# A change to a kernel

A Trainium2 kernel in raw Bass. Each change is traced through the code before it is run; then its result is given, and at the end why.

## The inputs

The reference program's inputs, by name, type and shape:

~~~text
L0_attn_x: float32 [8, 512, 256]
L0_attn_Wq: float32 [256, 256]
L0_attn_Wk: float32 [256, 256]
L0_attn_Wv: float32 [256, 256]
L0_attn_Wb: float32 [256, 4]
L0_attn_conv_q: float32 [256, 1, 4]
L0_attn_conv_k: float32 [256, 1, 4]
L0_attn_conv_v: float32 [256, 1, 4]
L0_attn_g: float32 [64]
L0_attn_Wo: float32 [256, 256]
L0_ffn_centroids: float32 [8, 256]
L0_ffn_ln_g: float32 [8, 256]
L0_ffn_ln_b: float32 [8, 256]
L0_ffn_w1: float32 [8, 256, 1024]
L0_ffn_b1: float32 [8, 1024]
L0_ffn_w2: float32 [8, 1024, 256]
L0_ffn_b2: float32 [8, 256]
~~~

## The kernel

This version passes the check below. Parts that the changes do not touch are left out, as marked.

~~~python
import concourse.bass as bass
from concourse import mybir
from contextlib import ExitStack
P = 128
D = 256
B, L = 8, 512
T = B * L
NT = T // P
TB = L // P
NH, HD = 4, 64
C = 64
NC = L // C
KS = 4
# ... lines 14 to 16 left out
EPS = 1e-5
LEVELS = [2, 4, 8, 16, 32]
NL = len(LEVELS)
CORR = B
# ... lines 21 to 27 left out
for _n, _w in (("ident", P), ("ones", P), ("head_ones", P),
               ("head_cols", 2), ("neg_upper", P), ("first_merge", P),
               ("merge", NL * P), ("minus_2i", P), ("tril_rows", B * CORR), ("earlier", P),
# ... lines 31 to 37 left out
for _n, _w in (("taps", 6 * KS), ("ln_g", E * 2), ("ln_b", E * 2), ("b1", E * FC), ("g", 1), ("cw", 2 * (E + NH))):
# ... lines 39 to 41 left out
def block_kernel(nc, x, con, ids, prm, wqkv, wo, w1, w2, b2, out):
# ... lines 43 to 45 left out
    with ctx:
        def sb(name, shape, dt=fp32):
            return ctx.enter_context(nc.sbuf_tensor(name, shape, dt))
        def sem(name):
            return ctx.enter_context(nc.semaphore(name))
# ... lines 51 to 56 left out
        def w1_of(slot, k, h):
            return W[:, bass.ds(slot * WE + (k * F + h * 512), 512)]
        def w2_of(slot, c):
            return W[:, bass.ds(slot * WE + (2 * F + c * D), D)]
# ... lines 61 to 67 left out
        def con_(name, lo=0, n=None):
            a, w = CON[name]
            return CO[:, a + lo:a + lo + (w if n is None else n)]
        def prm_(name, lo=0, n=None):
            a, w = PRM[name]
# ... lines 73 to 78 stand in the diff
        RS = sb("RS", [P, 4, NT])
        AB = sb("AB", [P, NT, E + NH])
        MX = sb("MX", [P, NT])
        ALPHA = sb("ALPHA", [P, NT])
        BETA = sb("BETA", [P, NT, NH])
# ... lines 84 to 87 left out
        XT = sb("XT", [P, 2, L])
        QKV = sb("QKV", [P, 6, L])
        KK = sb("KK", [P, TB, 3 * D])
        KTT = sb("KTT", [P, 4, L])
        RAW = [sb(f"RAW{i}", [P, KS - 1 + L]) for i in range(2)]
        SQ = sb("SQ", [P, 2, L])
# ... lines 94 to 100 stand in the diff
        KWU = sb("KWU", [P, 4, NC])
        KEEP = sb("KEEP", [P, 2, NC])
        SD = sb("SD", [P, 2, NC + 1])
# ... lines 104 to 116 stand in the diff
        HT = sb("HT", [P, FC, P])
        YO = sb("YO", [P, D])
        CUR = [sb(f"CUR{i}", [P, 1], i32) for i in range(2)]
        YT = [H[:, :, :].rearrange("p a b -> p (a b)").rearrange("p (t d) -> p t d", d=D),
              HT[:, :, :].rearrange("p a b -> p (a b)").rearrange("p (t d) -> p t d", d=D)]
        RT = [v[:, a, o:o + 256] for v in (Y2, YS) for a in range(2) for o in (0, 256)]
        RB = SQ[:, :, :].rearrange("p a b -> p (a b)")
        RSM = sb("RSM", [P, 3, E])
        SCR = sb("SCR", [P, 2, NT])
        PS = [ctx.enter_context(nc.psum_tensor(f"PS{i}", [P, 512], fp32)) for i in range(8)]
# ... lines 127 to 138 left out
        s_xt_stored = [sem(f"xt_stored{i}") for i in range(2)]
# ... lines 140 to 168 left out
        s_gates_ready = sem("gates_ready")
# ... lines 170 to 172 left out
        s_h_ps = sem("h_ps")
        s_xgt_ready = sem("xgt_ready")
        s_ht_ps = sem("ht_ps")
        s_y_ps = sem("y_ps")
        s_ht_dve = sem("ht_dve")
# ... lines 178 to 184 stand in the diff
        s_wu_done = sem("wu_done")
        s_t1_done = sem("t1_done")
        s_t1_read = sem("t1_read")
        s_kwu_ready = sem("kwu_ready")
        s_a_done = sem("a_done")
        s_a_masked = sem("a_masked")
        s_lt_ready = sem("lt_ready")
        s_xt_init = sem("xt_init")
        s_q8_k = sem("q8_k")
        s_q8_r = sem("q8_r")
        s_q8_kr = sem("q8_kr")
        s_lv1_done = sem("lv1_done")
# ... lines 197 to 203 stand in the diff
        s_pp_ready = sem("pp_ready")
        s_wu_read = sem("wu_read")
        s_keep_ready = sem("keep_ready")
        s_scan_ready = sem("scan_ready")
# ... lines 208 to 213 stand in the diff
        s_yn_r = sem("yn_r")
        s_o_ready = sem("o_ready")
        s_proj_done = sem("proj_done")
        s_ksq_ready = sem("ksq_ready")
        s_rstd_ln = sem("rstd_ln")
        s_aff_done = sem("aff_done")
# ... lines 220 to 228 stand in the diff
        s_x_init = sem("x_init")
        s_xy_ready = sem("xy_ready")
        s_lv2_done = sem("lv2_done")
        s_yn_done = sem("yn_done")
        s_yn_ln = sem("yn_ln")
        block = ctx.enter_context(nc.Block())
        rows = "(t p) d -> p t d"
        def chunks(ap, k=NC):
            return ap.rearrange("p h (n c) -> p h n c", n=k)
        def cols(v, half, s):
            return v.rearrange("p (n c) -> p n c", c=2 * s)[:, :, half * s:half * s + s]
        def is_block(j):
            return not isinstance(j, int) or 0 <= j < NBLK
        def parts_of(b):
            first, last = (isinstance(b, int) and b == n for n in (0, B - 1))
            js = [SETS * b + (FIRST_SETS - 1 - SETS + r) for r in range(SETS)]
            if first:
# ... lines 246 to 249 left out
            lo, hi = (FIRST_SLOT if first else 0), (SUM_SLOT - 3 if last else SLOTS)
# ... lines 251 to 258 left out
        def _(sp):
            sp.dma_start(CO[:, :], con).then_inc(s_ld_con, 16)
            for g in range(B):
                sp.dma_start(XX[:, g * TB:(g + 1) * TB, :],
                             x[g * L:(g + 1) * L, :].rearrange(rows, p=P)).then_inc(s_ld_x[g], 16)
# ... lines 264 to 274 left out
            def store_norms(i, h):
                sp.wait_ge(s_xn2_ready, 2 * i + h + 1)
                sp.sem_inc(s_wait_carrier, 1)
                sp.dma_start(ffn_rows[bass.ds((2 * i + h) * L, L), :].rearrange(rows, p=P),
# ... lines 279 to 281 left out
                for k in range(2):
                    sp.dma_start(xn_cols[k, :, bass.ds((2 * i + h) * L, L)], XTA[h][:, k, :]
                                 ).then_inc(s_xt_stored[h], 16)
# ... lines 285 to 313 left out
            def fetch(g):
                if g >= 2:
                    sp.wait_ge(s_out_stored[g % 2], 16 * (g // 2))
                sp.dma_start(YT[g % 2], expert_rows[g * L:(g + 1) * L, :].rearrange(rows, p=P)
# ... lines 318 to 320 left out
            for g in range(B):
                sp.wait_ge(s_summed, g + 1)
                sp.dma_start(out[g * L:(g + 1) * L, :].rearrange(rows, p=P), YT[g % 2]
# ... lines 324 to 329 left out
        def _(pool):
            for i in range(2):
                last = pool.memset(RAW[i][:, 0:KS - 1], 0.0)
# ... lines 333 to 335 left out
            def residual(i, h):
# ... lines 337 to 340 left out
                v = XX[:, bass.ds((2 * i + h) * TB, TB), :]
# ... lines 342 to 347 left out
            for t in range(NT):
                pool.indirect_dma_start(out=slot_token,
                                        out_offset=bass.IndirectOffsetOnAxis(ap=SLOT[:, t:t + 1], axis=0),
                                        in_=IDS[:, t:t + 1], in_offset=None).then_inc(s_slot_scattered, 16)
            def rows_of(j):
                pool.wait_ge(s_rows_in, 16 * j)
                pool.sem_inc(s_wait_carrier, 1)
                pool.tensor_copy(CUR[0][:, :], IDX[:, bass.ds(j, 1)]).then_inc(s_idx_cur[0], 1)
# ... lines 356 to 359 left out
                pool.indirect_dma_start(out=XG[:, :], out_offset=None, in_=ffn_rows,
                                        in_offset=bass.IndirectOffsetOnAxis(ap=CUR[0][:, 0:1], axis=0),
                                        bounds_check=T - 1, oob_is_err=False).then_inc(s_rows_in, 16)
            def put(j):
                pool.wait_ge(s_y_out, 16 * j)
                pool.sem_inc(s_wait_carrier, 1)
                pool.tensor_copy(CUR[1][:, :], IDX[:, bass.ds(j, 1)]).then_inc(s_idx_cur[1], 1)
# ... lines 367 to 370 left out
                pool.indirect_dma_start(out=expert_rows,
                                        out_offset=bass.IndirectOffsetOnAxis(ap=CUR[1][:, 0:1], axis=0),
# ... lines 373 to 390 left out
        def _(dve):
# ... lines 392 to 396 left out
            def tile_of(g, t):
                return XX[:, bass.ds(g * TB + t, 1), :].rearrange("p a d -> p (a d)")
# ... lines 399 to 408 left out
            def normalise(i, h):
# ... lines 410 to 412 left out
                for n in range(2):
                    ins = dve.scalar_tensor_tensor(RS[:, 2 + n, bass.ds(g * TB, TB)],
                                                   MV[h][:, :, 0], -1.0,
                                                   RS[:, n, bass.ds(g * TB, TB)], ALU.mult, ALU.mult)
                ins.then_inc(s_shift, 1)
                dve.wait_ge(s_shift, g + 1)
                if not (isinstance(i, int) and i == 0):
                    dve.wait_ge(s_xn_t, g - 1)
                    dve.wait_ge(s_xx_ready, g - 1)
                for t in range(TB):
                    ins = dve.tensor_scalar(XN[h][:, t, :], tile_of(g, t), RS[:, 0, bass.ds(g * TB + t, 1)],
                                            RS[:, 2, bass.ds(g * TB + t, 1)], ALU.mult, ALU.add)
# ... lines 425 to 446 left out
            rank8 = con_("rank8").unsqueeze(1).to_broadcast([P, NT, E])
            chain(dve.tensor_tensor(te[1], te[0], rank8, ALU.mult))
# ... lines 449 to 453 left out
            dve.reciprocal(ALPHA[:, :], ALPHA[:, :]).then_inc(s_gates_ready, 1)
            chain(dve.tensor_scalar(BETA[:, :, :], BETA[:, :, :], 1.0, None, ALU.add))
            dve.reciprocal(BETA[:, :, :], BETA[:, :, :]).then_inc(s_gates_ready, 1)
            dve.wait_ge(s_counts, 1)
            chain(dve.tensor_copy(et[3], PS[7][:, 0:256].rearrange("p (t e) -> p e t", e=E)))
            chain(dve.tensor_tensor_scan(RT[4], con_("not_first"), RT[3], 0.0, ALU.mult, ALU.add))
            total = et[4][:, :, NT - 1:NT]
            chain(dve.tensor_tensor(et[5], total.to_broadcast([P, E, NT]),
                                    con_("thresholds").rearrange("p (e k) -> p e k", e=E), ALU.is_gt))
            chain(dve.tensor_reduce(RSM[:, 0, :], et[5], AX, ALU.add))
            chain(dve.tensor_tensor_scan(RSM[:, 1, :], ones[:, 0:E], RSM[:, 0, :], 0.0, ALU.mult, ALU.add))
            chain(dve.tensor_tensor(RSM[:, 2, :], RSM[:, 1, :], RSM[:, 0, :], ALU.subtract))
            chain(dve.tensor_scalar(RSM[:, 2, :], RSM[:, 2, :], float(P), None, ALU.mult))
# ... lines 467 to 470 left out
            chain(dve.tensor_tensor(te[7], te[6], te[2], ALU.mult))
# ... lines 472 to 476 left out
            chain(dve.tensor_tensor(jb, con_("block_ids").rearrange("p (j e) -> p j e", e=E),
# ... lines 478 to 481 left out
            chain(dve.tensor_scalar(e3, eb, float(RING), float(-RING), ALU.is_ge, ALU.mult))
            chain(dve.tensor_scalar(e6, eb, float(2 * RING), float(-RING), ALU.is_ge, ALU.mult))
# ... lines 484 to 487 left out
            for k in range(2):
                dve.tensor_scalar(WOG[:, k, :], WOG[:, k, :], prm_("g"), None, ALU.mult).then_inc(s_wog_ready, 1)
            dve.sem_inc(s_finished, 1)
            def combine(g):
                dve.wait_ge(s_yt_in[g % 2], 16 * (g // 2) + 16)
                dve.wait_ge(s_base_ready, 2 * g + 2)
                for t in range(TB):
                    n = g * TB + t
                    ins = dve.scalar_tensor_tensor(YT[g % 2][:, t, :], YT[g % 2][:, t, :], ALPHA[:, n:n + 1],
                                                   XX[:, n, :], ALU.mult, ALU.add)
                ins.then_inc(s_summed, 1)
            def expert(j):
                return dve.value_load(EB[0:1, 0, bass.ds(j, 1)], min_val=0, max_val=E - 1)
            def rows_in(j):
# ... lines 502 to 504 left out
                for k in range(2):
                    ins = dve.tensor_scalar(XGT[:, k, :], PS[6][:, k * P:(k + 1) * P],
                                            PR[:, bass.ds(e * 2 + (PRM["ln_g"][0] + k), 1)],
                                            PR[:, bass.ds(e * 2 + (PRM["ln_b"][0] + k), 1)], ALU.mult, ALU.add)
                ins.then_inc(s_xgt_ready, 1)
            def relu(j):
# ... lines 511 to 513 left out
                for c in range(4, FC):
                    ins = dve.tensor_scalar(HT[:, c, :], PS[6][:, (c - 4) * P:(c - 3) * P],
                                            PR[:, bass.ds(e * FC + (PRM["b1"][0] + c), 1)], 0.0, ALU.add, ALU.max)
                ins.then_inc(s_ht_dve, 1)
            def finish(j):
# ... lines 519 to 521 left out
                dve.tensor_tensor(YO[:, :], PS[7][:, 0:D], B2[:, bass.ds(e, 1), :].rearrange("p a d -> p (a d)"),
                                  ALU.add).then_inc(s_finished, 1)
            def part(todo):
                for j, n in next(todo):
                    if n == 0 and is_block(j + 1):
                        rows_in(j + 1)
                    elif n == 1 and is_block(j - 1):
                        finish(j - 1)
                    elif n == 4 and is_block(j):
                        relu(j)
                    elif n == 6:
                        combine(j)
            def tap(f, m, j):
                if j == 0:
# ... lines 536 to 560 stand in the diff
                if first:
                    dve.wait_ge(s_xx_ready, B)
                    for h in range(2):
                        dve.wait_ge(s_xn2_stored[h], 16 * (B // 2))
                for p in range(2):
                    for t in (2 * p, 2 * p + 1):
                        dve.wait_ge(s_t1_done, 4 * b + t + 1)
                        ps = PS[(1, 3)[t % 2]]
                        kk = KK[:, t, 0:2 * D].rearrange("p (a h d) -> p a h d", a=2, h=NH)
                        for a in range(2):
                            dve.tensor_tensor(kk[:, a], ps[:, 0:D].rearrange("p (h d) -> p h d", h=NH),
                                              CF[:, t, a, :].unsqueeze(2).to_broadcast([P, NH, HD]), ALU.mult)
                        dve.tensor_tensor(KK[:, t, 2 * D:3 * D].rearrange("p (h d) -> p h d", h=NH),
                                          ps[:, D:2 * D].rearrange("p (h d) -> p h d", h=NH),
                                          BETA[:, bass.ds(b * TB + t, 1), :].rearrange("p a h -> p (a h)")
                                          .unsqueeze(2).to_broadcast([P, NH, HD]), ALU.mult
                                          ).then_inc(s_t1_read, 1)
                    for _ in range(4):
# ... lines 579 to 585 stand in the diff
                dve.wait_ge(s_a_masked, b + 1)
                dve.tensor_tensor(lt, lt, ident.unsqueeze(1).to_broadcast([P, TB, P]), ALU.add
                                  ).then_inc(s_lt_ready, 1)
                dve.wait_ge(s_lt_ready, b + 1)
                dve.tensor_tensor(XY[:, 1, :].rearrange("p (t c) -> p t c", c=P), lt,
                                  con_("first_merge").unsqueeze(1).to_broadcast([P, TB, P]), ALU.mult
                                  ).then_inc(s_xt_init, 1)
                for h in range(2):
                    ins = dve.tensor_tensor(Q8[1][:, h], q8[h], k8[h], ALU.mult)
                ins.then_inc(s_q8_k, 1)
                dve.wait_ge(s_q8_r, b + 1)
                dve.wait_ge(s_q8_k, b + 1)
                dve.tensor_tensor(Q8[1][:, :, :, :], Q8[1][:, :, :, :], Q8[2][:, :, :, :], ALU.mult
# ... lines 599 to 601 left out
                for l, s in enumerate(LEVELS):
                    dve.wait_ge(s_lv1_done, NL * b + l + 1)
                    dve.tensor_tensor(WV[:, :].rearrange("p (t c) -> p t c", c=P),
                                      PS[2][:, :].rearrange("p (t c) -> p t c", c=P),
                                      con_("merge", l * P, P).unsqueeze(1).to_broadcast([P, TB, P]), ALU.mult
                                      ).then_inc(s_lv1_read, 1)
                    part(todo)
                    if l == 1:
                        dve.wait_ge(s_a8_done, b + 1)
                        dve.tensor_tensor(A8[:, :, :], PS[3][:, 0:64].rearrange("p (n c) -> p n c", c=CORR),
                                          con_("tril_rows").rearrange("p (b c) -> p b c", b=B)
                                          [:, bass.ds(b, 1), :].to_broadcast([P, NC, CORR]), ALU.mult
                                          ).then_inc(s_a8_masked, 1)
                        dve.wait_ge(s_a8_masked, b + 1)
                        dve.wait_ge(s_q8_n, b + 1)
# ... lines 617 to 625 stand in the diff
                                         XY[:, 1, :].rearrange("p (t c) -> p t c", c=P), 3.0,
# ... lines 627 to 632 stand in the diff
                    if t or not first:
                        dve.wait_ge(s_kwu_ready, 4 * b + t - 1)
                    pp = PP[:, t % 2]
                    for a in range(2):
                        ins = dve.tensor_tensor(pp[:, 2 * a:2 * a + 2, :],
                                                ps[:, a * D:(a + 1) * D].rearrange("p (h c) -> p h c", h=2),
                                                KTT[:, 0:2, t * P:(t + 1) * P], ALU.mult)
                    ins.then_inc(s_pp_ready, 1)
                    dve.tensor_copy(WU8[:, :, 2 * t:2 * t + 2, :],
                                    ps.rearrange("p (c n k) -> p c n k", c=4, n=2)[:, :, :, 0:CORR]
# ... lines 643 to 648 left out
                dve.tensor_scalar(KEEP[:, :, :], KWU[:, 0:2, :], -1.0, 1.0, ALU.mult, ALU.add
                                  ).then_inc(s_keep_ready, 1)
                dve.wait_ge(s_keep_ready, b + 1)
                if first:
                    dve.wait_ge(s_sd_zero, 1)
                for h in range(2):
                    ins = dve.tensor_tensor_scan(SD[:, h, 1:NC + 1], KEEP[:, h, :], KWU[:, 2 + h, :], 0.0,
                                                 ALU.mult, ALU.add)
# ... lines 657 to 659 left out
                for h in range(2):
                    ins = dve.tensor_tensor(chunks(Y2[:, :, :])[:, h], chunks(QKV[:, 4:6, :])[:, h],
                                            SD[:, h, 0:NC].unsqueeze(2).to_broadcast([P, NC, C]), ALU.mult)
                ins.then_inc(s_y_ready, 1)
                sd8 = SD[:, :, 0:NC].unsqueeze(3).to_broadcast([P, 2, NC, CORR])
                dve.wait_ge(s_wu_read, 4 * b + 4)
                dve.tensor_tensor(Q8[5][:, :, :, :], WU8[:, 0:2], sd8, ALU.mult).then_inc(s_u8_b, 1)
                dve.wait_ge(s_u8_b, 3 * b + 1)
                dve.tensor_tensor(Q8[5][:, :, :, :], WU8[:, 2:4], Q8[5][:, :, :, :], ALU.subtract
                                  ).then_inc(s_u8_b, 1)
                dve.wait_ge(s_u8_b, 3 * b + 2)
                dve.wait_ge(s_u8_a, b + 1)
                dve.tensor_tensor(Q8[5][:, :, :, :], Q8[5][:, :, :, :], Q8[4][:, :, :, :], ALU.mult
# ... lines 673 to 675 left out
                y8 = chunks(Y2[:, :, :])
                for h in range(2):
                    ins = dve.tensor_tensor(y8[:, h, :, 0:CORR], y8[:, h, :, 0:CORR], Q8[5][:, h], ALU.add)
                ins.then_inc(s_y_fixed, 1)
                part(todo)
                part(todo)
                dve.wait_ge(s_ysq_ready, b + 1)
# ... lines 683 to 698 stand in the diff
                    dve.wait_ge(s_wo_done, 2 * b + u + 1)
                    v = XX[:, bass.ds(b * TB + 2 * u, 2), :]
                    dve.tensor_tensor(v, PS[(1, 3)[u]][:, :].rearrange("p (t d) -> p t d", t=2), v, ALU.add
                                      ).then_inc(s_base_ready, 1)
            dve.wait_ge(s_pads_zeroed, 1)
# ... lines 704 to 709 stand in the diff
            with dve.Fori(1, B - 2) as b:
                back(b, True)
            back(B - 2, True)
            back(B - 1, False)
            combine(B - 1)
        @block.scalar
        def _(act):
            log_exp = "natural_log_exp_and_others"
            act.preload_act_table_set(log_exp)
            act.wait_ge(s_ld_con, 16)
            def load_xt(f):
                if not (isinstance(f, int) and f == 0):
                    act.wait_ge(s_proj_done, 6 * f)
                for k in range(2):
                    act.dma_start(XT[:, k, :], xn_cols[k, :, bass.ds(f * L, L)]).then_inc(s_xt_in, 16)
            def project(f, m):
                n = 6 * f + m
                act.wait_ge(s_proj_done, n + 1)
                if not (isinstance(f, int) and f == 0 and m < 2):
                    act.wait_ge(s_conv, (KS - 1) * (n - 1))
# ... lines 730 to 740 stand in the diff
                act.sem_inc(s_wait_carrier, 1)
                var = MV[h][:, :, 1]
                act.activation(RS[:, 0, bass.ds(g * TB, TB)], var, ACT.Ln, bias=eps)
                act.activation(RS[:, 1, bass.ds(g * TB, TB)], var, ACT.Ln, scale=1.0 + EPS, bias=eps_sq
                               ).then_inc(s_rstd_ln, 1)
                act.wait_ge(s_rstd_ln, g + 1)
                act.sem_inc(s_wait_carrier, 1)
                act.activation(RS[:, 0:2, bass.ds(g * TB, TB)], RS[:, 0:2, bass.ds(g * TB, TB)], ACT.Exp,
                               scale=-0.5).then_inc(s_rstd, 1)
            def norms(i, h):
                late = not (isinstance(i, int) and i == 0)
# ... lines 752 to 756 left out
                for t in range(TB):
                    ins = act.activation(XN2[h][:, t, :], XX[:, bass.ds(g * TB + t, 1), :]
                                         .rearrange("p a d -> p (a d)"), ACT.Identity,
                                         scale=RS[:, 1, bass.ds(g * TB + t, 1)],
                                         bias=RS[:, 3, bass.ds(g * TB + t, 1)])
                ins.then_inc(s_xn2_ready, 1)
                act.wait_ge(s_xn_t, g + 1)
                if late:
                    act.wait_ge(s_aff_done, g - 1)
                    act.wait_ge(s_xt_stored[h], 32 * i)
                for k in range(2):
                    ins = act.activation(XTA[h][:, k, :], PS[2 * h + k][:, :], ACT.Copy)
# ... lines 769 to 771 left out
            def affinities(g, h):
                act.wait_ge(s_aff_done, g + 1)
                act.activation(AB[:, bass.ds(g * TB, TB), :],
                               PS[4 + h][:, 0:TB * (E + NH)].rearrange("p (t n) -> p t n", t=TB), ACT.Copy
# ... lines 776 to 786 left out
            act.wait_ge(s_xt_stored[0], 32)
# ... lines 788 to 793 left out
            project(0, 0)
            act.wait_ge(s_route_a, 1)
            act.wait_ge(s_ab_ready, B)
            act.activation(ALPHA[:, :], MX[:, :], ACT.Exp, scale=-1.0).then_inc(s_gate_exp, 1)
            act.activation(BETA[:, :, :], AB[:, :, E:E + NH], ACT.Exp, scale=-1.0).then_inc(s_gate_exp, 1)
            def hidden(j, h):
                act.wait_ge(s_h_ps, 2 * j + h + 1)
                if not (isinstance(j, int) and j == 0):
                    act.wait_ge(s_ht_ps, 2 * j + h - 1)
                act.activation(H[:, h, :], PS[4 + h][:, :], ACT.Copy).then_inc(s_h_act, 1)
            def relu(j):
                e = act.value_load(EB[0:1, 0, bass.ds(j, 1)], min_val=0, max_val=E - 1)
                act.wait_ge(s_ht_ps, 2 * j + 1)
                act.wait_ge(s_y_ps, j)
                for c in range(4):
                    ins = act.activation(HT[:, c, :], PS[6][:, c * P:(c + 1) * P], ACT.Relu,
                                         bias=PR[:, bass.ds(e * FC + (PRM["b1"][0] + c), 1)])
                ins.then_inc(s_ht_act, 1)
            def part(todo):
                for j, n in next(todo):
                    if n == 2 and is_block(j):
                        relu(j)
                    elif n == 3 and is_block(j + 1):
                        hidden(j + 1, 0)
                    elif n == 5 and is_block(j + 1):
                        hidden(j + 1, 1)
            def silu_kv(f):
                act.wait_ge(s_conv, (KS - 1) * (6 * f + 4))
# ... lines 822 to 853 stand in the diff
                    part(todo)
                    part(todo)
                    for t in (2 * p, 2 * p + 1):
                        act.wait_ge(s_t2_done, 4 * b + t + 1)
                        act.activation(KTT[:, :, t * P:(t + 1) * P],
                                       PS[(1, 3)[t % 2]][:, :].rearrange("p (c t) -> p c t", c=4), ACT.Copy
                                       ).then_inc(s_t2_read, 1)
                    part(todo)
                    part(todo)
                part(todo)
# ... lines 864 to 869 stand in the diff
                    act.wait_ge(s_lv2_done, NL * b + l + 1)
                    nb = L // (2 * s)
                    if l < NL - 1:
                        out_ = bass.AP(XY, 0, [[2 * L, P], [L + s, 2], [2 * s, nb], [1, s]])
                        act.activation(out_, PS[2][:, :].rearrange("p (x n c) -> p x n c", x=2, c=s), ACT.Copy
                                       ).then_inc(s_lv2_read, 1)
                    else:
# ... lines 877 to 884 stand in the diff
                if more:
                    silu_kv(f)
                for _ in range(TB - 1):
                    part(todo)
                act.wait_ge(s_y_fixed, b + 1)
# ... lines 890 to 896 stand in the diff
                for h in range(2):
                    act.wait_ge(s_yn_done, 2 * b + h + 1)
                    act.activation(YS[:, h, :], PS[2 + h][:, :], ACT.Ln).then_inc(s_yn_ln, 1)
# ... lines 900 to 924 stand in the diff
                back(b, True)
            back(B - 2, True)
            back(B - 1, False)
        @block.tensor
        def _(pe):
            pe.wait_ge(s_ld_con, 16)
            pe.wait_ge(s_ld_prm, 16)
            def columns(i, h):
                g = 2 * i + h
                pe.wait_ge(s_xn_ready, g + 1)
                if not (isinstance(i, int) and i == 0):
# ... lines 936 to 941 left out
            def affinities(i, h):
                g = 2 * i + h
                n = E + NH
                pe.wait_ge(s_xt_ready, g + 1)
                if not (isinstance(i, int) and i == 0):
                    pe.wait_ge(s_ab_ready, g - 1)
                for t in range(TB):
                    for k in range(2):
                        ins = pe.matmul(PS[4 + h][:, t * n:(t + 1) * n], XTA[h][:, k, t * P:(t + 1) * P],
# ... lines 951 to 961 left out
            def rows_t(j):
                pe.wait_ge(s_rows_in, 16 * j + 16)
                if not (isinstance(j, int) and j == 0):
# ... lines 965 to 968 left out
            def slot_of(j):
                return pe.value_load(EB[0:1, 1, bass.ds(j, 1)], min_val=0, max_val=RING - 1)
            def up(j, h):
                slot = slot_of(j)
                if h == 0:
                    e = pe.value_load(EB[0:1, 0, bass.ds(j, 1)], min_val=0, max_val=E - 1)
                    pe.wait_ge(s_w_ready, e + 1)
                    pe.wait_ge(s_xgt_ready, j + 1)
                if not (isinstance(j, int) and j == 0):
# ... lines 978 to 1001 left out
            def part(todo):
                for j, n in next(todo):
                    if n == 0:
                        if is_block(j + 1):
                            rows_t(j + 1)
                        if is_block(j - 1):
                            down(j - 1, 0)
                    elif n == 1 and is_block(j - 1):
                        down(j - 1, 1)
                    elif n in (2, 4) and is_block(j):
                        turn(j, (n - 2) // 2)
                    elif n in (3, 5) and is_block(j + 1):
                        up(j + 1, (n - 3) // 2)
# ... lines 1015 to 1045 stand in the diff
                            pe.wait_ge(s_t2_read, 4 * b + t - 1)
                        for c in range(4):
                            ins = pe.transpose(PS[(1, 3)[t % 2]][:, c * P:(c + 1) * P],
                                               QKV[:, c, t * P:(t + 1) * P], ident)
                        ins.then_inc(s_t1_done, 1)
                    part(todo)
                    part(todo)
                    for t in (2 * p, 2 * p + 1):
                        pe.wait_ge(s_t1_read, 4 * b + t + 1)
# ... lines 1055 to 1061 left out
                for t in range(TB):
                    sl = slice(t * P, (t + 1) * P)
                    for h in range(2):
                        ins = pe.matmul(PS[1][:, sl], KTT[:, h, sl], KTT[:, 2 + h, sl], start=(h == 0), stop=(h == 1))
                ins.then_inc(s_a_done, 1)
                part(todo)
                part(todo)
                pe.wait_ge(s_xt_init, b + 1)
                for t in range(TB):
# ... lines 1071 to 1081 stand in the diff
                        sl = slice(t * P, (t + 1) * P)
                        ins = pe.matmul(PS[2][:, sl], LT[:, sl], XY[:, 0, sl], start=True, stop=True)
                    ins.then_inc(s_lv1_done, 1)
                    if l == 0:
                        pe.wait_ge(s_q8_kr, b + 1)
                        for h in range(2):
# ... lines 1088 to 1095 stand in the diff
                    for x in range(2) if l < NL - 1 else (1,):
                        for t in range(TB):
                            o = PS[2][:, (x * TB + t) * 64:(x * TB + t + 1) * 64]
                            wv = WV[:, t * P:(t + 1) * P]
                            if x == 0:
                                ins = pe.matmul(o.rearrange("p (n c) -> p n c", n=nb), XY[:, 1, t * P:(t + 1) * P],
                                                cols(wv, 0, s), start=True, stop=True)
                            else:
# ... lines 1104 to 1111 stand in the diff
                for t in range(TB):
                    if t == 0:
                        pe.wait_ge(s_a8_masked, b + 1)
                    elif t > 1:
                        pe.wait_ge(s_wu_read, 4 * b + t - 1)
                    for c in range(4):
                        ins = pe.matmul(PS[(3, 1)[t % 2]][:, c * P:(c + 1) * P],
                                        KK[:, t, (2 + c) * P:(3 + c) * P], WV[:, t * P:(t + 1) * P],
# ... lines 1120 to 1128 stand in the diff
                pe.wait_ge(s_wu_read, 4 * b + 4)
# ... lines 1130 to 1139 stand in the diff
                    for t in (2 * u, 2 * u + 1):
                        for h in range(2):
                            ins = pe.matmul(PS[(1, 3)[u]][:, (t % 2) * D:(t % 2 + 1) * D],
                                            Y2[:, h, t * P:(t + 1) * P], WOG[:, h, :],
                                            start=(h == 0), stop=(h == 1))
# ... lines 1145 to 1149 left out
            for k in range(2):
                project(0, 0, k)
            pe.wait_ge(s_route_a, 2)
            pe.wait_ge(s_ab_ready, B)
            pe.matmul(PS[6][:, 0:256], con_("earlier"), RT[2], start=True, stop=True)
            pe.matmul(PS[7][:, 0:256], ones, RT[2], start=True, stop=True).then_inc(s_counts, 1)
            for m in range(1, 6):
                for k in range(2):
# ... lines 1158 to 1163 stand in the diff
            back(B - 2, True)
            back(B - 1, False)
def constants():
    import numpy as np
    p = np.arange(P)[:, None]
# ... lines 1169 to 1171 left out
    parts = {
        "ident": np.eye(P), "ones": np.ones((P, P)), "head_ones": same_head,
        "head_cols": (p // HD == np.arange(2)[None, :]),
        "neg_upper": -lower.T,
        "minus_2i": -2.0 * np.eye(P),
        "tril_rows": np.tile((np.arange(CORR)[None, :] <= np.arange(B)[:, None]).reshape(1, -1), (P, 1)),
# ... lines 1178 to 1182 left out
        "eps": np.full((P, 1), EPS), "eps_sq": np.full((P, 1), EPS * EPS),
# ... lines 1184 to 1193 left out
def kernel(L0_attn_x, L0_attn_Wq, L0_attn_Wk, L0_attn_Wv, L0_attn_Wb, L0_attn_conv_q, L0_attn_conv_k,
# ... lines 1195 to 1202 left out
    taps = np.concatenate([np.asarray(w).reshape(2, P, KS).transpose(1, 0, 2).reshape(P, 2 * KS)
                           for w in (L0_attn_conv_k, L0_attn_conv_v, L0_attn_conv_q)], 1)
    cw = np.concatenate([np.asarray(L0_ffn_centroids).T, np.asarray(L0_attn_Wb)], 1)
    prm = np.concatenate([taps, by_part(L0_ffn_ln_g, 2), by_part(L0_ffn_ln_b, 2), by_part(L0_ffn_b1, FC),
                          np.tile(np.asarray(L0_attn_g), 2).reshape(P, 1),
                          cw.reshape(2, P, E + NH).transpose(1, 0, 2).reshape(P, -1)], 1)
# ... lines 1209 to 1219 left out
    return r.results[0]["out"].reshape(B, L, D)
~~~

## The check

Each version is built for the chip and then run in the instruction-level simulator with its race detector on. The run must end, and the outputs must be finite and agree with the reference within bounds. A version can fail by a data race, a semaphore race, a deadlock, NaN or inf, wrong values, a read of memory that it has not written, or a refusal by the build. The simulator fills memory that was never written with NaN and refuses most reads of bytes that still belong to an earlier tile.

## Change 1, to the kernel above

~~~diff
--- before.py
+++ after.py
@@ -73,6 +73,8 @@
             return PR[:, a + lo:a + lo + (w if n is None else n)]
         ident, ones, eps = con_("ident"), con_("ones"), con_("eps")
         eps_sq = con_("eps_sq")
+        def conv_of(m):
+            return QKV[:, m, :] if m < 4 else QC[:, m - 4, :]
         CW = prm_("cw").rearrange("p (k n) -> p k n", k=2)
         ST = [sb(f"ST{h}", [P, TB, 6]) for h in range(2)]
         MV = [sb(f"MV{h}", [P, TB, 2]) for h in range(2)]
@@ -94,7 +96,8 @@
         YS = sb("YS", [P, 2, L])
         RK = sb("RK", [P, TB, NH])
         CF = sb("CF", [P, TB, 2, NH])
-        LL = sb("LL", [P, 2, L])
+        LT = sb("LT", [P, L])
+        QC = sb("QC", [P, 2, L])
         XY = sb("XY", [P, 2, L])
         WV = sb("WV", [P, L])
         WU8 = sb("WU8", [P, 4, NC, CORR])
@@ -104,13 +107,12 @@
         Y2 = sb("Y2", [P, 2, L])
         Q8 = [sb(f"Q8_{i}", [P, 2, NC, CORR]) for i in range(6)]
         A8 = sb("A8", [P, NC, CORR])
-        PP = LL[:, :, :].rearrange("p a (c t) -> p a c t", t=P)
-        LT = LL[:, 1, :]
+        PP = XY[:, :, :].rearrange("p a (c t) -> p a c t", t=P)
         KKf = KK[:, :, :].rearrange("p t c -> p (t c)")
         XN = [KKf[:, h * TB * D:(h + 1) * TB * D].rearrange("p (t d) -> p t d", d=D) for h in range(2)]
         XN2 = [KKf[:, 2 * TB * D:3 * TB * D].rearrange("p (t d) -> p t d", d=D),
                KTT[:, 0:2, :].rearrange("p c t -> p (c t)").rearrange("p (t d) -> p t d", d=D)]
-        XTA = [KTT[:, 2:4, :], LL[:, :, :]]
+        XTA = [KTT[:, 2:4, :], QC[:, :, :]]
         XG = sb("XG", [P, D])
         XGT = sb("XGT", [P, 2, P])
         H = sb("H", [P, 2, 512])
@@ -178,7 +180,7 @@
         s_proj_read = sem("proj_read")
         s_conv = sem("conv")
         s_silu_q = sem("silu_q")
-        s_y_fixed = sem("y_fixed")
+        s_q8_n = sem("q8_n")
         s_q8_sq = sem("q8_sq")
         s_k_rn = sem("k_rn")
         s_coef = sem("coef")
@@ -197,7 +199,6 @@
         s_lv1_read = sem("lv1_read")
         s_a8_done = sem("a8_done")
         s_a8_masked = sem("a8_masked")
-        s_q8_n = sem("q8_n")
         s_u8_a = sem("u8_a")
         s_lv2_read = sem("lv2_read")
         s_tt_ready = sem("tt_ready")
@@ -208,6 +209,7 @@
         s_wo_done = sem("wo_done")
         s_y_ready = sem("y_ready")
         s_u8_b = sem("u8_b")
+        s_y_fixed = sem("y_fixed")
         s_ysq_ready = sem("ysq_ready")
         s_qsq_ready = sem("qsq_ready")
         s_ys_ready = sem("ys_ready")
@@ -220,9 +222,8 @@
         s_h_act = sem("h_act")
         s_ht_act = sem("ht_act")
         s_silu_kv = sem("silu_kv")
-        s_ssk_done = sem("ssk_done")
+        s_head_ss = sem("head_ss")
         s_k_ln = sem("k_ln")
-        s_q8_ss = sem("q8_ss")
         s_q8_ln = sem("q8_ln")
         s_t2_done = sem("t2_done")
         s_t2_read = sem("t2_read")
@@ -536,25 +537,26 @@
                     dve.wait_ge(s_proj_read, 6 * f + m + 1)
                 else:
                     dve.wait_ge(s_conv, (6 * f + m) * (KS - 1) + j)
-                v = QKV[:, m, :]
+                v = conv_of(m)
                 dve.scalar_tensor_tensor(v, RAW[m % 2][:, j:j + L], prm_("taps", m * KS + j, 1), v,
                                          ALU.mult, ALU.add).then_inc(s_conv, 1)
+            def q8_squares(f):
+                dve.wait_ge(s_silu_q, f + 1)
+                dve.wait_ge(s_q8_n, f)
+                for h in range(2):
+                    q8 = chunks(QKV[:, 4:6, :])[:, h, :, 0:CORR]
+                    ins = dve.tensor_tensor(Q8[0][:, h], q8, q8, ALU.mult)
+                ins.then_inc(s_q8_sq, 1)
+            def coefficients(f):
+                dve.wait_ge(s_k_rn, f + 1)
+                dve.tensor_tensor(CF[:, :, 1, :], CF[:, :, 0, :], BETA[:, bass.ds(f * TB, TB), :], ALU.mult
+                                  ).then_inc(s_coef, 1)
             def back(b, more):
                 f = b + 1
                 first = isinstance(b, int) and b == 0
                 todo = parts_of(b)
-                dve.wait_ge(s_silu_q, b + 1)
-                dve.wait_ge(s_y_fixed, b)
                 q8 = [chunks(QKV[:, 4:6, :])[:, h, :, 0:CORR] for h in range(2)]
                 k8 = [chunks(KTT[:, 0:2, :])[:, h, :, 0:CORR] for h in range(2)]
-                for h in range(2):
-                    ins = dve.tensor_tensor(Q8[0][:, h], q8[h], q8[h], ALU.mult)
-                ins.then_inc(s_q8_sq, 1)
-                dve.wait_ge(s_k_rn, b + 1)
-                if first:
-                    dve.wait_ge(s_gates_ready, 2)
-                beta = BETA[:, bass.ds(b * TB, TB), :]
-                dve.tensor_tensor(CF[:, :, 1, :], CF[:, :, 0, :], beta, ALU.mult).then_inc(s_coef, 1)
                 part(todo)
                 dve.wait_ge(s_coef, b + 1)
                 dve.wait_ge(s_wu_done, 4 * b)
@@ -579,7 +581,7 @@
                         part(todo)
                 dve.wait_ge(s_kwu_ready, 4 * b)
                 dve.wait_ge(s_a_done, b + 1)
-                lt = LT.rearrange("p (t c) -> p t c", c=P)
+                lt = LT[:, :].rearrange("p (t c) -> p t c", c=P)
                 dve.tensor_tensor(lt, PS[1][:, :].rearrange("p (t c) -> p t c", c=P),
                                   con_("neg_upper").unsqueeze(1).to_broadcast([P, TB, P]), ALU.mult
                                   ).then_inc(s_a_masked, 1)
@@ -617,9 +619,9 @@
                         for h in range(2):
                             ins = dve.tensor_tensor(Q8[4][:, h], Q8[3][:, h], A8[:, :, :], ALU.mult)
                         ins.then_inc(s_u8_a, 1)
-                    if more and l:
+                    if more:
                         for j in range(KS - 1):
-                            tap(f, l - 1, j)
+                            tap(f, l, j)
                     part(todo)
                 dve.wait_ge(s_lv2_read, NL * b + NL)
                 dve.scalar_tensor_tensor(WV[:, :].rearrange("p (t c) -> p t c", c=P),
@@ -627,6 +629,9 @@
                                          con_("minus_2i").unsqueeze(1).to_broadcast([P, TB, P]),
                                          ALU.mult, ALU.add).then_inc(s_tt_ready, 1)
                 part(todo)
+                if more:
+                    for j in range(KS - 1):
+                        tap(f, 5, j)
                 for t in range(TB):
                     dve.wait_ge(s_wu_done, 4 * b + t + 1)
                     ps = PS[(3, 1)[t % 2]][:, :]
@@ -683,16 +688,14 @@
                 dve.wait_ge(s_qsq_ready, b + 1)
                 dve.tensor_tensor(YS[:, :, :], YS[:, :, :], SQ[:, :, :], ALU.add).then_inc(s_ys_ready, 1)
                 if more:
-                    for j in range(KS - 1):
-                        tap(f, 4, j)
+                    q8_squares(f)
                 part(todo)
                 part(todo)
                 for h in range(2):
                     dve.wait_ge(s_yn_r, 2 * b + h + 1)
                     dve.tensor_tensor(Y2[:, h, :], Y2[:, h, :], YS[:, h, :], ALU.mult).then_inc(s_o_ready, 1)
                 if more:
-                    for j in range(KS - 1):
-                        tap(f, 5, j)
+                    coefficients(f)
                 part(todo)
                 part(todo)
                 for u in range(2):
@@ -704,6 +707,9 @@
             for m in range(6):
                 for j in range(KS - 1):
                     tap(0, m, j)
+            q8_squares(0)
+            dve.wait_ge(s_gates_ready, 2)
+            coefficients(0)
             dve.wait_ge(s_eblk_ready, 3)
             dve.wait_ge(s_ld_b2, 16)
             back(0, True)
@@ -730,11 +736,8 @@
                 if m == 0:
                     act.wait_ge(s_t1_done, 4 * f)
                     act.wait_ge(s_ksq_ready, f)
-                if m == 4:
-                    act.wait_ge(s_y_fixed, f)
-                    act.wait_ge(s_qsq_ready, f)
                 act.activation(RAW[m % 2][:, KS - 1:KS - 1 + L], PS[0][:, :], ACT.Copy)
-                act.activation(QKV[:, m, :], PS[0][:, :], ACT.Copy, scale=prm_("taps", m * KS + KS - 1, 1)
+                act.activation(conv_of(m), PS[0][:, :], ACT.Copy, scale=prm_("taps", m * KS + KS - 1, 1)
                                ).then_inc(s_proj_read, 1)
             def scales(g, h):
                 act.wait_ge(s_stats, 2 * g + 2)
@@ -822,32 +825,31 @@
                 act.activation(QKV[:, 0:4, :], QKV[:, 0:4, :], ACT.Silu).then_inc(s_silu_kv, 1)
             def silu_q(f):
                 act.wait_ge(s_conv, (KS - 1) * (6 * f + 6))
-                act.activation(QKV[:, 4:6, :], QKV[:, 4:6, :], ACT.Silu).then_inc(s_silu_q, 1)
+                act.wait_ge(s_y_fixed, f)
+                act.activation(QKV[:, 4:6, :], QC[:, :, :], ACT.Silu).then_inc(s_silu_q, 1)
             def squares_k(f):
                 act.wait_ge(s_silu_kv, f + 1)
                 act.wait_ge(s_ys_ready, f)
                 act.activation(SQ[:, :, :], QKV[:, 0:2, :], ACT.Square).then_inc(s_ksq_ready, 1)
+            def head(f):
+                act.wait_ge(s_head_ss, f + 1)
+                act.wait_ge(s_k_rn, f)
+                act.activation(RK[:, :, :], PS[0][:, 0:TB * NH].rearrange("p (t h) -> p t h", t=TB), ACT.Ln
+                               ).then_inc(s_k_ln, 1)
+                act.wait_ge(s_u8_a, f)
+                act.activation(Q8[0][:, :, :, :], PS[0][:, P:2 * P].rearrange("p (h n c) -> p h n c", h=2, n=NC),
+                               ACT.Ln).then_inc(s_q8_ln, 1)
+                act.wait_ge(s_k_ln, f + 1)
+                act.wait_ge(s_t1_read, 4 * f)
+                act.activation(CF[:, :, 0, :], RK[:, :, :], ACT.Exp, scale=-0.5).then_inc(s_k_rn, 1)
+                act.wait_ge(s_q8_ln, f + 1)
+                act.activation(Q8[2][:, :, :, :], Q8[0][:, :, :, :], ACT.Exp, scale=-0.5).then_inc(s_q8_r, 1)
+                act.activation(Q8[3][:, :, :, :], Q8[0][:, :, :, :], ACT.Exp, scale=0.5).then_inc(s_q8_n, 1)
+                act.wait_ge(s_silu_q, f + 1)
+                act.activation(SQ[:, :, :], QKV[:, 4:6, :], ACT.Square, scale=EPS ** 0.5).then_inc(s_qsq_ready, 1)
             def back(b, more):
                 f = b + 1
                 todo = parts_of(b)
-                act.preload_act_table_set(log_exp)
-                act.wait_ge(s_ssk_done, b + 1)
-                act.wait_ge(s_k_rn, b)
-                act.activation(RK[:, :, :], PS[2][:, 0:TB * NH].rearrange("p (t h) -> p t h", t=TB), ACT.Ln
-                               ).then_inc(s_k_ln, 1)
-                act.wait_ge(s_k_ln, b + 1)
-                act.wait_ge(s_t1_read, 4 * b)
-                act.activation(CF[:, :, 0, :], RK[:, :, :], ACT.Exp, scale=-0.5).then_inc(s_k_rn, 1)
-                act.wait_ge(s_q8_ss, b + 1)
-                act.wait_ge(s_q8_n, b)
-                act.wait_ge(s_u8_a, b)
-                act.activation(Q8[0][:, :, :, :], PS[3][:, 0:128].rearrange("p (h n c) -> p h n c", h=2, n=NC),
-                               ACT.Ln).then_inc(s_q8_ln, 1)
-                act.wait_ge(s_q8_ln, b + 1)
-                act.activation(Q8[2][:, :, :, :], Q8[0][:, :, :, :], ACT.Exp, scale=-0.5).then_inc(s_q8_r, 1)
-                act.activation(Q8[3][:, :, :, :], Q8[0][:, :, :, :], ACT.Exp, scale=0.5).then_inc(s_q8_n, 1)
-                act.wait_ge(s_silu_q, b + 1)
-                act.activation(SQ[:, :, :], QKV[:, 4:6, :], ACT.Square, scale=EPS ** 0.5).then_inc(s_qsq_ready, 1)
                 part(todo)
                 act.wait_ge(s_kwu_ready, 4 * b)
                 for p in range(2):
@@ -864,6 +866,8 @@
                 part(todo)
                 act.wait_ge(s_x_init, b + 1)
                 act.activation(XY[:, 0, :], PS[3][:, :], ACT.Copy).then_inc(s_xy_ready, 1)
+                if more:
+                    project(f, 0)
                 part(todo)
                 for l, s in enumerate(LEVELS):
                     part(todo)
@@ -877,8 +881,8 @@
                         act.activation(XY[:, 1, :].rearrange("p (n c) -> p n c", c=2 * s)[:, :, s:2 * s],
                                        PS[2][:, L // 2:L].rearrange("p (n c) -> p n c", c=s), ACT.Copy
                                        ).then_inc(s_lv2_read, 1)
-                    if more and l < 4:
-                        project(f, l)
+                    if more:
+                        project(f, l + 1)
                     part(todo)
                 part(todo)
                 part(todo)
@@ -890,7 +894,8 @@
                 act.wait_ge(s_o_ready, 2 * b)
                 act.activation(YS[:, :, :], Y2[:, :, :], ACT.Square, scale=HD ** -0.5).then_inc(s_ysq_ready, 1)
                 if more:
-                    project(f, 4)
+                    silu_q(f)
+                    squares_k(f)
                 part(todo)
                 part(todo)
                 act.preload_act_table_set(log_exp)
@@ -900,25 +905,23 @@
                     act.wait_ge(s_yn_ln, 2 * b + h + 1)
                     act.activation(YS[:, h, :], YS[:, h, :], ACT.Exp, scale=-0.5).then_inc(s_yn_r, 1)
                 if more:
-                    project(f, 5)
+                    head(f)
                     if not (isinstance(b, int) and b == B - 2):
                         load_xt(f + 1)
                 part(todo)
                 part(todo)
-                if more:
-                    squares_k(f)
-                part(todo)
-                part(todo)
-                if more:
-                    silu_q(f)
+                part(todo)
+                part(todo)
+            for h in range(2):
+                act.wait_ge(s_xt_stored[h], 32 * (B // 2))
             for m in range(1, 6):
                 project(0, m)
-            for h in range(2):
-                act.wait_ge(s_xt_stored[h], 32 * (B // 2))
             load_xt(1)
             silu_kv(0)
+            silu_q(0)
             squares_k(0)
-            silu_q(0)
+            act.preload_act_table_set(log_exp)
+            head(0)
             act.wait_ge(s_eblk_ready, 3)
             back(0, True)
             with act.Fori(1, B - 2) as b:
@@ -1015,31 +1018,31 @@
             def project(f, m, k):
                 if k == 0:
                     pe.wait_ge(s_proj_read, 6 * f + m)
+                    if m == 0 and not (isinstance(f, int) and f == 0):
+                        pe.wait_ge(s_k_ln, f)
+                        pe.wait_ge(s_q8_ln, f)
                     if m == 0:
                         pe.wait_ge(s_xt_in, 32 * f + 32)
                 ins = pe.matmul(PS[0][:, :], WQKV[:, k, m * P:(m + 1) * P], XT[:, k, :],
                                 start=(k == 0), stop=(k == 1))
                 if k:
                     ins.then_inc(s_proj_done, 1)
+            def head(f):
+                pe.wait_ge(s_ksq_ready, f + 1)
+                pe.wait_ge(s_q8_sq, f + 1)
+                pe.wait_ge(s_proj_read, 6 * f + 6)
+                for t in range(TB):
+                    for h in range(2):
+                        pe.matmul(PS[0][:, t * NH + 2 * h:t * NH + 2 * h + 2], SQ[:, h, t * P:(t + 1) * P],
+                                  con_("head_cols"), start=True, stop=True)
+                pe.matmul(PS[0][:, P:2 * P], con_("head_ones"), Q8[0][:, :, :, :].rearrange("p h n c -> p (h n c)"),
+                          start=True, stop=True).then_inc(s_head_ss, 1)
             def back(b, more):
                 f = b + 1
-                first = isinstance(b, int) and b == 0
                 todo = parts_of(b)
-                pe.wait_ge(s_ksq_ready, b + 1)
-                pe.wait_ge(s_lv2_read, NL * b)
-                pe.wait_ge(s_yn_ln, 2 * b)
-                for t in range(TB):
-                    for h in range(2):
-                        ins = pe.matmul(PS[2][:, t * NH + 2 * h:t * NH + 2 * h + 2], SQ[:, h, t * P:(t + 1) * P],
-                                        con_("head_cols"), start=True, stop=True)
-                ins.then_inc(s_ssk_done, 1)
-                pe.wait_ge(s_q8_sq, b + 1)
+                part(todo)
+                pe.wait_ge(s_silu_kv, b + 1)
                 pe.wait_ge(s_base_ready, 2 * b)
-                pe.matmul(PS[3][:, 0:128], con_("head_ones"), Q8[0][:, :, :, :].rearrange("p h n c -> p (h n c)"),
-                          start=True, stop=True).then_inc(s_q8_ss, 1)
-                part(todo)
-                pe.wait_ge(s_silu_kv, b + 1)
-                pe.wait_ge(s_q8_ln, b + 1)
                 for p in range(2):
                     for t in (2 * p, 2 * p + 1):
                         if p:
@@ -1071,11 +1074,14 @@
                     sl = slice(t * P, (t + 1) * P)
                     ins = pe.transpose(PS[3][:, sl], XY[:, 1, sl], ident)
                 ins.then_inc(s_x_init, 1)
+                if more:
+                    project(f, 0, 0)
+                    project(f, 0, 1)
                 part(todo)
                 for l, s in enumerate(LEVELS):
                     if l == 0:
                         pe.wait_ge(s_xy_ready, b + 1)
-                        pe.wait_ge(s_k_ln, b + 1)
+                        pe.wait_ge(s_yn_ln, 2 * b)
                     else:
                         pe.wait_ge(s_lv2_read, NL * b + l)
                     for t in range(TB):
@@ -1088,8 +1094,8 @@
                             ins = pe.matmul(PS[3][:, 0:64], ones, Q8[1][:, h].rearrange("p n c -> p (n c)"),
                                             start=(h == 0), stop=(h == 1))
                         ins.then_inc(s_a8_done, 1)
-                    if more and l < 4:
-                        project(f, l, 0)
+                    if more:
+                        project(f, l + 1, 0)
                     part(todo)
                     pe.wait_ge(s_lv1_read, NL * b + l + 1)
                     nb = P // (2 * s)
@@ -1104,8 +1110,8 @@
                                 ins = pe.matmul(o.rearrange("p (n c) -> p n c", n=nb), wv,
                                                 cols(XY[:, 1, t * P:(t + 1) * P], 1, s), start=True, stop=True)
                     ins.then_inc(s_lv2_done, 1)
-                    if more and l < 4:
-                        project(f, l, 1)
+                    if more:
+                        project(f, l + 1, 1)
                     part(todo)
                 part(todo)
                 pe.wait_ge(s_tt_ready, b + 1)
@@ -1120,9 +1126,6 @@
                                         start=True, stop=True)
                     ins.then_inc(s_wu_done, 1)
                     part(todo)
-                if more:
-                    project(f, 4, 0)
-                    project(f, 4, 1)
                 part(todo)
                 part(todo)
                 pe.wait_ge(s_ys_ready, b + 1)
@@ -1130,10 +1133,9 @@
                 for h in range(2):
                     pe.matmul(PS[2 + h][:, :], con_("head_ones"), YS[:, h, :], start=True, stop=True
                               ).then_inc(s_yn_done, 1)
+                part(todo)
                 if more:
-                    project(f, 5, 0)
-                    project(f, 5, 1)
-                part(todo)
+                    head(f)
                 part(todo)
                 pe.wait_ge(s_o_ready, 2 * b + 2)
                 for u in range(2):
@@ -1158,6 +1160,7 @@
                     project(0, m, k)
             pe.wait_ge(s_wog_ready, 2)
             pe.wait_ge(s_eblk_ready, 3)
+            head(0)
             back(0, True)
             with pe.Fori(1, B - 2) as b:
                 back(b, True)
~~~

### Trace

1. Hunks in order.
   - `conv_of` sends m=4,5 to `QC`.
   - `LL` becomes `LT` plus `QC`, a growth of 2048 B per partition.
   - `PP` moves onto `XY`, and `XTA[1]` onto `QC`.
   - `s_ssk_done` and `s_q8_ss` merge into `s_head_ss`. Other semaphores only move.
   - DVE: `q8_squares` and `coefficients` leave the block start. Taps shift one level earlier, with m=5 after the levels.
   - ACT: `silu_q` writes `QKV[:, 4:6]` from `QC`. `head(f)` reads PS[0]. `project`, `silu_q` and `squares_k` move earlier. The `s_xt_stored` wait precedes `project(0, 1..5)`.
   - PE: `head(f)` writes PS[0]. `project` moves earlier. The PS[2] and PS[3] statistics go away, with their waits.

2. `PP` on `XY`. `pp = PP[:, t % 2]` is `XY[:, 0]` at t=0 and `XY[:, 1]` at t=1. Is `XY` still read then?
   - The last PE reads are the level matmuls. The last DVE read is the instruction that increments `s_tt_ready`.
   - PE passes `pe.wait_ge(s_tt_ready, b + 1)` before the matmuls counted by `s_wu_done`, and DVE waits `4 * b + t + 1` before `pp`. Closed.

3. Opposite direction: the next block overwrites `XY[:, 1]` at `s_xt_init` and `XY[:, 0]` at `s_xy_ready`.
   - DVE first passes `dve.wait_ge(s_kwu_ready, 4 * b)`, which covers four `PP` consumers per earlier block. ACT follows through `s_xt_init` and `s_x_init`.
   - The consumer's own lines are left out, but the count 4b is what `s_kwu_ready` names.

4. `QC` as `XTA[1]`. Project m=4 at f=0 overwrites it.
   - Stores: four groups of 32 give 128 = `32 * (B // 2)`, now waited before `project(0, 1)`. The PE affinity reads are over by `act.wait_ge(s_ab_ready, B)`.
   - Both close, and SP's stores need only earlier ACT output.

5. `QC` in steady state.
   - `silu_q(f)` waits `(KS - 1) * (6 * f + 6)`, 18 at f=0 and 36 at f=1. The taps give 3 each for m=0..4 in levels 0..4 and 3 for m=5 afterwards, 18 per block.
   - Its overwrite of `QKV[:, 4:6]` follows `s_y_fixed` f, after the last DVE q readers of block f-1. ACT's own Square of q came earlier, in `head(f-1)`, and DVE waits `s_qsq_ready` before `s_ys_ready`, which `squares_k` then needs.
   - That Square precedes this Silu: ACT raises `s_lv2_read` in block f-1 after the Square, DVE waits for it before it raises `s_y_fixed`, and `silu_q(f)` waits `s_y_fixed` f.
   - The next `project(f, 4)` overwrites `QC` after `head` waited `s_silu_q`. No gap.

6. PS[0] is shared by projections and head.
   - PE `head(f)` waits `s_proj_read` 6f+6, so all six copies are out.
   - `project(f, 0, 0)` waits `s_k_ln` f and `s_q8_ln` f, one per head for heads 0..f-1. At f=1 both are 1, from `head(0)`.
   - Head columns 0..15 and 128..255 are single start/stop matmuls, so one clearing the bank's written-bits harms nobody. The single increment on the last matmul covers earlier ones, since the Trainium skill on TensorE has matmuls completing in program order.

7. `SQ` and `Q8`.
   - Squares of k go in after `s_ys_ready` f. PE reads them, and ACT's Square of q waits `s_head_ss` f+1.
   - `Q8[0]`: DVE writes after `s_q8_n` f, and ACT overwrites after `s_head_ss` and `s_u8_a` f. `s_u8_a` also covers `Q8[2]` and `Q8[3]` of block f-1.
   - `CF[:, :, 0]` waits `s_t1_read` 4f, four per block. `coefficients(0)` keeps `s_gates_ready` 2. Count by count this holds.

8. Waits removed on PE.
   - PS[2]: `s_yn_ln` 2b now stands before level 0, its first visible use. The last level evacuation precedes `s_tt_ready`.
   - PS[1] and PS[3]: `s_base_ready` 2b stays before the transposes. PS[3]'s yn read precedes `s_o_ready`, hence the wo matmuls.
   - The `s_q8_ln` wait guarded PS[3], which head no longer uses.

9. Projections in the levels.
   - ACT `project(f, 0)` waits `s_t1_done` 4f, `s_ksq_ready` f and `s_conv` 18f-3, all met by then.
   - Level 0: PE `project(f, 1, 0)` waits `s_proj_read` 6f+1, given after the `XY` copy. Level 4: m=5 at 6f+5.
   - DVE `tap(f, 0)` needs 6f+1. The m=5 taps come after level 4's ACT copy. `RAW` reuse waits 3(n-1).
   - `load_xt(f + 1)` waits `s_proj_done` 6f+6 before overwriting `XT`. No cycle.

10. Tail of the block against `part`. Matching ends gives positions in parts: ACT ysq, `silu_q` and `squares_k` after 27. DVE `s_y_fixed` is after 27, `s_ys_ready` and `q8_squares` after 29. PE yn matmuls are after 29, head after 30. ACT `head` is after 29. Some counts rest on part calls in unprinted lines.
    - ACT's `squares_k(f)` waits `s_ys_ready` f, which DVE gives only two parts further on. Can DVE's parts 28 and 29 need ACT's part 28?
    - The closest link is ACT relu at n=2, which frees PS[6] for PE turn at n=4, which feeds DVE relu at n=4.
    - With one stage per slot, n=2 in 28 puts n=4 in 30, beyond DVE's need. Hidden at n=3 or 5 serves turns of the next set.
    - Packing of stages into slots (lines 246 to 258) is not printed. A dense first block could tighten this, so the question is not closed entirely.

11. PE head at 30 needs DVE at 29 and ACT at 27, which fits. ACT head at 29 waits for PE past part 30, which uses ACT parts up to 29 if a slot holds one stage. DVE `coefficients` at 31 needs ACT at 29. Fine.

12. Prelude. DVE `q8_squares(0)` needs ACT `silu_q(0)`, which needs DVE taps issued before it. PE `head(0)` follows `s_wog_ready` and `s_eblk_ready`. WOG is scaled by DVE earlier. The producers of `s_eblk_ready` are unprinted, though block values are computed before the taps.

13. Tables: `silu_q` and `squares_k` run before `preload_act_table_set(log_exp)`, and `head` after it, also at f=0. The removed preload at block start leaves only Copy and Relu before the next Silu. The Trainium skill on ScalarE has cheap functions in every set.

14. Weighing. Every new alias has a covering wait, and the semaphore counts agree at first, middle and last trips. The riskiest new access is `PP` over `XY`, closed by `s_wu_done` behind `s_tt_ready` and by `s_kwu_ready` 4b. The residual danger is a deadlock from the two-part lead of `squares_k`, possible only if slots are packed tightly. A pass is forecast.

Verdict before the run: it passes the check (chance of passing: 77 in 100).

### Result

The version passed the check.

## Why change 1 passed

A near version failed with a data race:

~~~text
RaceCondition: Single-core race (core 0)
WRITE(QC) without proper synchronization with prior op READ(QC) that updates xt_stored1 to 112, but this WRITE only waited on xt_stored1 >= 96. The prior op is SDMA packets on HWDGE queue of SP (qSPDynamicHW) engines 0,1,2,3,4,5,6,7,8,9,10,11,12,13,14,15 (#36 on engine 0).
Prior Instruction I-126 :  SP DMACopy out=[dt.float32@xn_cols_set:R[SP_tmp_124][[4096, 128], [1, 512]], R64[SP_bcreg1_lo:SP_bcreg1_hi]] in=[dt.float32@QC_set:[[1024, 128], [1, 512]], R64[SP_bcreg1_lo:SP_bcreg1_hi]] queue=qSPDynamicHW mode=Copy oob_is_err=True cce_op=AluOpType.bypass single_packet=False ant_dge_precooked=True  update:S[xt_stored1]+=16
[cut]
~~~

From that version to this one:

~~~diff
--- before.py
+++ after.py
@@ -913,8 +913,8 @@
                 part(todo)
                 part(todo)
+            for h in range(2):
+                act.wait_ge(s_xt_stored[h], 32 * (B // 2))
             for m in range(1, 6):
                 project(0, m)
-            for h in range(2):
-                act.wait_ge(s_xt_stored[h], 32 * (B // 2))
             load_xt(1)
             silu_kv(0)
~~~

The easiest place to break is the new alias `XTA = [KTT[:, 2:4, :], QC[:, :, :]]`. SP stores `XTA[h][:, k, :]` to `xn_cols` and adds 16 to `s_xt_stored[h]` per k, so four groups per h give 4 × 32 = 128. `conv_of(m)` now makes `project(0, 4)` and `project(0, 5)` write `QC`.

The last wait on this counter in `norms` is `act.wait_ge(s_xt_stored[h], 32 * i)`, 96 at i = 3. That covers only the three earlier groups. In this version `act.wait_ge(s_xt_stored[h], 32 * (B // 2))`, 128, stands before the projections.

The near version had the same wait after them. Its message names a WRITE(QC) that "only waited on xt_stored1 >= 96" against SP's read that brings the counter to 112, the k = 0 store of the last group. The write is likely `project(0, 4)`, which fills `QC[:, 0, :]`. The store with k = 1, ending at 128, would be open to `project(0, 5)` in the same way (not run).

In the passing kernel before the change, the late wait sufficed there: the alias was `LL`, while the projections wrote `QKV`. The deciding rule comes from the message: a compute engine's write over the source of a DMA on SP's queue, as here, needs a wait that covers that DMA.

On a chip. No chip run of this version is shown, and a pass in the simulator leaves that open.

The trace in hindsight. The forecast was right. Step 4 decided it: 128 waited before `project(0, 1)`, hence before m = 4. Step 14 ranks `PP` over `XY` as riskiest, while the near run failed on `QC`, which step 4 had closed. Step 3 rests on the left-out reader of `PP`, and step 12 on the unprinted producers of `s_eblk_ready`. Steps 10 and 11 rest partly on unprinted `part` calls and on a guess of one stage per slot. The pass settles step 10's doubt for the simulator: the earlier `squares_k(f)` causes no deadlock in this run.

To carry over. When a change makes an engine write a buffer that aliases the source of DMA stores, compute the stores' full semaphore total and check that a wait for it precedes the first new write, not merely the later loads.
